# A change to a kernel

A Trainium2 kernel in raw Bass for eight cores. Each change is traced through the code before it is run; then its result is given, and at the end why.

## The inputs

From the reference program:

~~~python
kernel_name = 'mk_macaron_d1_jaxref_2048_9d6e54'
def setup_inputs(seed: int = 0):
    np.random.seed(seed)
    _w = jnp.asarray
    def _L0_attn_setup():
        import jax, jax.numpy as jnp
        import numpy as np
        EPS = 1.1920929e-07
        def _rms(x):
            return x * jax.lax.rsqrt(jnp.mean(x * x, axis=-1, keepdims=True) + EPS)
        key = jax.random.key(seed)
        k0, k1, k2, k3 = jax.random.split(key, 4)
        B, S, D, DFF = (4, 2048, 2048, 8192)
        x = jax.random.normal(k0, (B, S, D), dtype=jnp.float32)
        w_qkv = jax.random.normal(k1, (3 * D, D), dtype=jnp.float32) * 0.02
        w_swiglu = jax.random.normal(k2, (2 * DFF, D), dtype=jnp.float32) * 0.02
        w_out = jax.random.normal(k3, (D, DFF), dtype=jnp.float32) * 0.02
        return {'x': x, 'w_qkv': w_qkv, 'w_swiglu': w_swiglu, 'w_out': w_out}
    _L0_attn_in = _L0_attn_setup()
    def _L0_ffn_setup():
        import jax, jax.numpy as jnp
        import numpy as np
        NUM_EXPERTS_PER_TOK = 2
        key = jax.random.key(seed)
        k1, k2, k3, k4 = jax.random.split(key, 4)
        B, S, D, O, E = (4, 2048, 2048, 2048, 8)
        x = jax.random.normal(k1, (B, S, D), dtype=jnp.float32)
        gate_w = jax.random.normal(k2, (E, D), dtype=jnp.float32) * (1.0 / np.sqrt(D))
        expert_w = jax.random.normal(k3, (E, O, D), dtype=jnp.float32) * (1.0 / np.sqrt(D))
        expert_b = jax.random.normal(k4, (E, O), dtype=jnp.float32) * 0.01
        return {'x': x, 'gate_w': gate_w, 'expert_w': expert_w, 'expert_b': expert_b}
    _L0_ffn_in = _L0_ffn_setup()
    _d = {
        "L0_attn_x": _L0_attn_in["x"],
        "L0_attn_w_qkv": _L0_attn_in["w_qkv"],
        "L0_attn_w_swiglu": _L0_attn_in["w_swiglu"],
        "L0_attn_w_out": _L0_attn_in["w_out"],
        "L0_ffn_gate_w": _L0_ffn_in["gate_w"],
        "L0_ffn_expert_w": _L0_ffn_in["expert_w"],
        "L0_ffn_expert_b": _L0_ffn_in["expert_b"],
    }
    _x0 = _d["L0_attn_x"]
    _d["L0_attn_x"] = jax.random.normal(jax.random.fold_in(jax.random.key(seed), 1), (8, 2048, 2048), dtype=_x0.dtype)
    del _x0
    return _d
~~~

## The kernel

This version passes the check below. Parts that the changes do not touch are left out, as marked.

~~~python
import numpy as np
import ml_dtypes
import concourse.bass as bass
import concourse.mybir as mybir
from concourse.bass_utils import run_bass_kernel_spmd
from contextlib import ExitStack
F32 = mybir.dt.float32
BF16 = mybir.dt.bfloat16
I32 = mybir.dt.int32
AF = mybir.ActivationFunctionType
ALU = mybir.AluOpType
AX = mybir.AxisListType
S = 2048
DM = 2048
DFF = 8192
NE = 8
NT = S // 128
ND = DM // 128
HALF = S // 2
NTH = NT // 2
EPS_RMS = 1.1920929e-07
EPS_LN = 1e-5
N_CORES = 8
ROW_BYTES = 8192
SB_BASE = 20448
SB_LIMIT = 229344
NBLK = 39
NEVEN = 20
MINB = 1
NQ = 16
WROW = 32768 // NQ
SKIP = 1 << 20
CREV, CTHR, CTOK = 0, 8, 24
CPOS = CTOK + NT
CODD = CPOS + NBLK
CVTH = CODD + NBLK
CSLOT = CVTH + NBLK
CQ = CSLOT + NBLK
CPART = CQ + NQ
CP16 = CPART + 1
NCST = CP16 + 1
def route_constants():
    p = np.arange(128, dtype=np.float32)[:, None]
    cst = np.zeros((128, NCST), np.float32)
    cst[:, CREV:CREV + 8] = 8.0 - np.arange(8)
    cst[:, CTHR:CTHR + 16] = 128.0 * np.arange(16)
    cst[:, CTOK:CTOK + NT] = 128.0 * np.arange(NT) + p
    step = np.arange(NBLK)
    cst[:, CPOS:CPOS + NBLK] = np.where(step % 2 == 0, step // 2, -1 - step // 2)
    cst[:, CODD:CODD + NBLK] = step % 2
    cst[:, CVTH:CVTH + NBLK] = np.where(step % 2 == 0, 0, NEVEN)
    cst[:, CSLOT:CSLOT + NBLK] = step + float(NBLK) * p
    cst[:, CQ:CQ + NQ] = np.arange(NQ)
    cst[:, CPART:CPART + 1] = p
    cst[:, CP16:CP16 + 1] = float(NQ) * p
    tail = np.zeros((128, NBLK, 4), np.int32)
    tail[:, :, 0] = S + np.arange(128)[:, None]
    tail[:, :, 1] = np.array([-1.0], np.float32).view(np.int32)[0]
    return cst, tail.reshape(128, NBLK * 4)
class Sem:
    __slots__ = ("h", "n")
    def __init__(self, nc, name):
        self.h = nc.alloc_semaphore(name)
        self.n = 0
    def inc(self, instr, k=1):
        instr.then_inc(self.h, k)
        self.n += k
        return instr
def build_program():
    nc = bass.Bass("TRN2", target_bir_lowering=False)
    d = nc.dram_tensor
    x_in = d("x", [S, DM], F32, kind="ExternalInput").ap()
    wqkvT_p2 = d("wqkvT_p2", [48, 128, DM], F32, kind="ExternalInput").ap()
    wuT_blk = d("wuT_blk", [64, 128, DM], F32, kind="ExternalInput").ap()
    wgT_blk = d("wgT_blk", [64, 128, DM], F32, kind="ExternalInput").ap()
    wout_blk = d("wout_blk", [4, 4, 128, 16 * 512], F32, kind="ExternalInput").ap()
    gateT = d("gateT", [DM, NE], F32, kind="ExternalInput").ap()
    expb = d("expb", [NE, DM], F32, kind="ExternalInput").ap()
    wexp_dram = d("wexp_d", [NE * 128 * NQ, WROW], F32, kind="ExternalInput").ap()
    y_out = d("y", [S, DM], F32, kind="ExternalOutput").ap()
    xs = d("xs", [S, DM], F32, kind="Internal").ap()
    def xsp(row):
        return xs, row
    scr_r = d("scr_r", [2, NT, 128], F32, kind="Internal").ap()
    qkv_dram = d("qkvd", [3 * DM, S], F32, kind="Internal").ap()
    c_ident_bf = nc.inline_tensor(np.eye(128, dtype=ml_dtypes.bfloat16), "c_ib").ap()
    c_ident_f = nc.inline_tensor(np.eye(128, dtype=np.float32), "c_if").ap()
    c_eps = nc.inline_tensor(
        np.tile(np.array([[EPS_LN, EPS_RMS, 1e-6, 0.0]], dtype=np.float32), (128, 1)),
        "c_eps").ap()
    cst_np, tail_np = route_constants()
    c_cst = nc.inline_tensor(cst_np, "c_cst").ap()
    c_tail = nc.inline_tensor(tail_np, "c_tail").ap()
    c_tri = nc.inline_tensor(np.triu(np.ones((128, 128)), 1).astype(ml_dtypes.bfloat16), "c_tri").ap()
    def at(name, shape, dtype, offset):
        offset += SB_BASE
        per = int(np.prod(shape[1:])) * mybir.dt.size(dtype)
        assert offset + per <= SB_LIMIT, f"sbuf overflow {name}: {offset + per}"
        return nc.alloc_sbuf_tensor_at(name, list(shape), dtype, offset=offset)
    o = [0]
    def nxt(name, shape, dtype):
        per = int(np.prod(shape[1:])) * mybir.dt.size(dtype)
        off = (o[0] + 31) // 32 * 32
        t = at(name, shape, dtype, off)
        o[0] = off + per
        return t
    ident_bf = nxt("ident_bf", [128, 128], BF16)
    ident_f = nxt("ident_f", [128, 128], F32)
    ones1_f = nxt("ones1_f", [1, 128], F32)
    gateT_bf = nxt("gateT_bf", [128, ND * NE], BF16)
    expb_bf = nxt("expb_bf", [128, DM], BF16)
    tri_bf = nxt("tri_bf", [128, 128], BF16)
    ones_bf = nxt("ones_bf", [128, 128], BF16)
    cst = nxt("cst", [128, NCST], F32)
    zeros = nxt("zeros", [128, HALF], F32)
    ceps = nxt("ceps", [128, 4], F32)
    assert o[0] <= 12288, o[0]
    o[0] = 12288
    lnsc = nxt("lnsc", [128, 48], F32)
    rq_all = nxt("rq_all", [128, NT], F32)
    rk_all = nxt("rk_all", [128, NT], F32)
    rqkT = nxt("rqkT", [NT, 128], F32)
    ln_tm_off = (o[0] + 31) // 32 * 32
    ln_tm = nxt("ln_tm", [128, DM], BF16)
    o[0] += 8192
    rqh_row = at("rqh_row", [1, HALF], F32, ln_tm_off)
    rkh_row = at("rkh_row", [1, HALF], F32, ln_tm_off + 4096)
    stats_all = nxt("stats_all", [128, NT * 8 * 6], F32)
    rkb = nxt("rkb", [128, HALF], F32)
    assert o[0] <= 49152, o[0]
    R1, R2, R2B, R3 = 49152, 114688, 147456, 180224
    yT = at("yT", [128, ND * S], BF16, R1)
    lnT = at("lnT", [128, ND * S], BF16, R2)
    h_sg = at("h_sg", [128, 16 * HALF], BF16, R2)
    wob = [at(f"wob{i}", [128, 16 * 512], BF16, R2B + i * 16384) for i in range(2)]
    wst = [at(f"wst{i}", [128, ND * 128], BF16, R3 + i * 4096) for i in range(2)]
    at1 = at("at1", [128, HALF], F32, R3 + 8192)
    at2 = at("at2", [128, HALF], F32, R3 + 12288)
    at3 = at("at3", [128, HALF], F32, R3 + 16384)
    at4 = at("at4", [128, HALF], F32, R3 + 20480)
    rqb = at("rqb", [128, HALF], F32, R3 + 24576)
    silu_t = at("silu_t", [128, HALF], F32, ln_tm_off)
    tmpout = [at(f"tmpout{i}", [128, 512], F32, ln_tm_off + 4096 + i * 2048)
              for i in range(4)]
    qkv_sb = [at(f"qkvsb{i}", [128, DM], F32, R3 + 8192 + i * 8192) for i in range(2)]
    accq = at("accq", [128, DM], F32, R1)
    acck = at("acck", [128, DM], F32, R1 + 8192)
    sq_t = at("sq_t", [128, DM], F32, R1 + 16384)
    ones_col = at("ones_col", [128, 1], F32, R1 + 24576)
    sk_row = at("sk_row", [1, DM], F32, R1 + 24608)
    vstrip = [at(f"vstrip{i}", [128, 512], F32, ln_tm_off + 8192 + i * 2048)
              for i in range(2)]
    ctx = ExitStack()
    pb = [ctx.enter_context(nc.psum_tensor(f"pb{i}", [128, 512], F32)) for i in range(8)]
    def pbf(i):
        return pb[i][:].bitcast(BF16)
    sems = {}
    def S_(name):
        if name not in sems:
            sems[name] = Sem(nc, "s_" + name)
        return sems[name]
    s_x = S_("x")
    s_pe = S_("pe")
    s_ve = S_("ve")
    s_se = S_("se")
    s_ev = S_("ev")
    s_ev2 = S_("ev2")
    s_sp = S_("sp")
    s_ad = S_("ad")
    s_od = S_("od")
    s_slq = [S_("slq0"), S_("slq1"), S_("slq2"), S_("slq3")]
    s_xl2 = [S_("xl2a"), S_("xl2b"), S_("xl2c"), S_("xl2d")]
    spill_q = [[], [], [], []]
    spill_all = []
    last_tr = [None]
    s_rr = S_("rr")
    adp_sems = [S_("adp0"), S_("adp1"), S_("adp2"), S_("adp3")]
    wsets = {}
    for nm in ("A", "B", "C", "D"):
        wsets[nm] = {"ld": [S_("wl" + nm + "0"), S_("wl" + nm + "1")], "i": 0, "done": []}
    def w_stream(g, setname, buf_list, src_ap):
        ws = wsets[setname]
        i = ws["i"]
        buf = buf_list[i % 2]
        if ws.get("pre"):
            sem, val = ws["pre"].pop(0)
            g.wait_ge(sem.h, val)
        if i >= 2:
            sem, val = ws["done"][i - 2]
            g.wait_ge(sem.h, val)
        ws["ld"][i % 2].inc(g.dma_start(
            out=buf[:], in_=src_ap, max_dma_last_dim=ROW_BYTES), 16)
        ws["i"] = i + 1
        return buf
    def vedge(v, instr):
        s_ve.inc(instr)
        v.wait_ge(s_ve.h, s_ve.n)
    def sedge(e, instr):
        s_se.inc(instr)
        e.wait_ge(s_se.h, s_se.n)
    blk_ctx = nc.Block()
    blk = blk_ctx.__enter__()
    s_bar = S_("bar")
    bar_n = [0]
    def barrier():
        bar_n[0] += 1
        tgt = 5 * bar_n[0]
        for ename in ("sync", "tensor", "vector", "scalar", "gpsimd"):
            def _f(e, tgt=tgt):
                e.drain()
                e.nop().then_inc(s_bar.h, 1)
                e.wait_ge(s_bar.h, tgt)
            getattr(blk, ename)(_f)
    s_cg = S_("cg")
    @blk.vector
    def _(v):
        v.memset(ones1_f[:], 1.0)
        s_ve.inc(v.memset(zeros[:], 0.0))
        s_ve.inc(v.memset(expb_bf[:], 0.0))
        s_ve.inc(v.memset(ones_bf[:], 1.0))
    @blk.sync
    def _(sy):
        s_x.inc(sy.dma_start(out=ident_bf[:], in_=c_ident_bf[:]), 16)
        s_x.inc(sy.dma_start(out=ceps[:], in_=c_eps[:]), 16)
        s_x.inc(sy.dma_start(out=ident_f[:], in_=c_ident_f[:]), 16)
        s_x.inc(sy.dma_start(out=cst[:], in_=c_cst[:]), 16)
        s_x.inc(sy.dma_start(out=tri_bf[:], in_=c_tri[:]), 16)
        sy.wait_ge(s_x.h, s_x.n)
    @blk.gpsimd
    def _(g):
        s_cg.inc(g.dma_start(out=gateT_bf[:].rearrange("p (c e) -> p c e", e=NE),
                             in_=gateT.rearrange("(c p) e -> p c e", p=128)), 16)
        g.wait_ge(s_ve.h, 2)
        s_cg.inc(g.dma_start(out=expb_bf[0:NE, :], in_=expb), 16)
        g.wait_ge(s_cg.h, s_cg.n)
    barrier()
    s_lnt = S_("lnt")
    ln2_tm = [at(f"ln2tm{i}", [128, DM], BF16, R3 + i * 4096) for i in range(2)]
    a1f32 = [at(f"a1f{i}", [128, DM], F32, R3 + 8192 + i * 8192) for i in range(2)]
    def emit_ln_stats(srcs, sb, pre_wait=()):
        n = len(srcs)
        L = lnsc
        @blk.vector
        def _(v):
            for s_, n_ in pre_wait:
                v.wait_ge(s_.h, n_)
            for ci in range(n):
                for i in range(4):
                    ins = v.bn_stats(stats_all[:, (sb + ci) * 24 + i * 6:
                                               (sb + ci) * 24 + (i + 1) * 6],
                                     srcs[ci][:, i * 512:(i + 1) * 512])
            vedge(v, ins)
            for ci in range(n):
                ins = v.bn_aggr(L[:, 2 * (sb + ci):2 * (sb + ci) + 2],
                                stats_all[:, (sb + ci) * 24:(sb + ci) * 24 + 24])
            vedge(v, ins)
    def emit_ln_batch(srcs, dst_lnT, col_of, rms_fold, accum_rows=None,
                      sb=0, prev_tr=None, pre_wait=(), skip_stats=False,
                      src_ready=None):
        n = len(srcs)
        L = lnsc
        mean_str = L[:, 2 * sb:2 * (sb + n):2]
        var_str = L[:, 2 * sb + 1:2 * (sb + n):2]
        rsd = L[:, 16 + sb:16 + sb + n]
        scl = L[:, 24 + sb:24 + sb + n]
        bia = L[:, 32 + sb:32 + sb + n]
        tmp = L[:, 40 + sb:40 + sb + n]
        if not skip_stats:
            emit_ln_stats(srcs, sb, pre_wait=pre_wait)
        @blk.scalar
        def _(e):
            e.wait_ge(s_ve.h, s_ve.n)
            sedge(e, e.activation(rsd, var_str, AF.Ln, bias=ceps[:, 0:1]))
            sedge(e, e.activation(rsd, rsd, AF.Exp, scale=-0.5))
        if rms_fold:
            @blk.vector
            def _(v):
                v.wait_ge(s_se.h, s_se.n)
                vedge(v, v.tensor_tensor(tmp, rsd, rsd, op=ALU.mult))
                vedge(v, v.tensor_tensor(tmp, var_str, tmp, op=ALU.mult))
            @blk.scalar
            def _(e):
                e.wait_ge(s_ve.h, s_ve.n)
                sedge(e, e.activation(tmp, tmp, AF.Ln, bias=ceps[:, 1:2]))
                sedge(e, e.activation(tmp, tmp, AF.Exp, scale=-0.5))
        @blk.vector
        def _(v):
            v.wait_ge(s_se.h, s_se.n)
            if rms_fold:
                vedge(v, v.tensor_tensor(scl, rsd, tmp, op=ALU.mult))
            else:
                vedge(v, v.tensor_copy(scl, rsd))
            ins = v.scalar_tensor_tensor(bia, mean_str, -1.0, scl,
                                         op0=ALU.mult, op1=ALU.mult)
            vedge(v, ins)
        affine_se = [0] * n
        affine_ve = [0] * n
        sc_ready = s_ve.n
        ad_marks = [adp_sems[0].n, adp_sems[1].n]
        width = dst_lnT.shape[1] // ND
        def emit_affine(ci):
            @blk.scalar
            def _(e):
                e.wait_ge(s_ve.h, sc_ready)
                if src_ready is not None:
                    e.wait_ge(src_ready[ci][0].h, src_ready[ci][1])
                if ci >= 2:
                    e.wait_ge(s_pe.h, tr_done[ci - 2])
                elif prev_tr is not None:
                    e.wait_ge(s_pe.h, prev_tr[ci])
                ins = e.activation(ln2_tm[ci % 2][:], srcs[ci][:], AF.Identity,
                                   bias=L[:, 32 + sb + ci:33 + sb + ci],
                                   scale=L[:, 24 + sb + ci:25 + sb + ci])
                s_se.inc(ins)
            affine_se[ci] = s_se.n
            if accum_rows is not None:
                @blk.vector
                def _(v):
                    if src_ready is not None:
                        v.wait_ge(src_ready[ci][0].h, src_ready[ci][1])
                    v.wait_ge(adp_sems[ci % 2].h, ad_marks[ci % 2])
                    ins = v.tensor_scalar(a1f32[ci % 2][:], srcs[ci][:],
                                          L[:, 24 + sb + ci:25 + sb + ci],
                                          L[:, 32 + sb + ci:33 + sb + ci],
                                          op0=ALU.mult, op1=ALU.add)
                    vedge(v, ins)
            affine_ve[ci] = s_ve.n
        tr_done = [0] * n
        emit_affine(0)
        for ci in range(n):
            col = col_of(ci)
            @blk.tensor
            def _(t):
                t.wait_ge(s_se.h, affine_se[ci])
                t.wait_ge(s_lnt.h, s_lnt.n)
                for h8 in range(2):
                    bank = 6 + h8
                    for i in range(8):
                        dt = h8 * 8 + i
                        ins = t.transpose(pbf(bank)[:, i * 128:(i + 1) * 128],
                                          ln2_tm[ci % 2][:, dt * 128:(dt + 1) * 128],
                                          ident_bf[:])
                    s_pe.inc(ins)
            tr_done[ci] = s_pe.n
            if accum_rows is not None:
                @blk.gpsimd
                def _(g):
                    g.wait_ge(s_ve.h, affine_ve[ci])
                    tgt_, r_ = xsp(accum_rows + ci * 128)
                    ins = g.dma_start(out=tgt_[r_:r_ + 128, :],
                                      in_=a1f32[ci % 2][:], accum_op=ALU.add)
                    adp_sems[ci % 2].inc(ins, 16)
                ad_marks[ci % 2] = adp_sems[ci % 2].n
            if ci + 1 < n:
                emit_affine(ci + 1)
            @blk.vector
            def _(v):
                for h8 in range(2):
                    v.wait_ge(s_pe.h, tr_done[ci] - 1 + h8)
                    bank = 6 + h8
                    src = pbf(bank)[:, 0:1024].rearrange("p (b i) -> p b i", b=8)
                    dsts = dst_lnT[:].rearrange("p (dt w) -> p dt w", dt=ND)[
                        :, h8 * 8:(h8 + 1) * 8, col:col + 128]
                    ins = v.tensor_copy(dsts, src)
                s_lnt.inc(ins)
                v.wait_ge(s_lnt.h, s_lnt.n)
        emit_ln_batch.last_affine = list(zip(affine_se, affine_ve))
        return tr_done
    MOE = 12288
    W_OFF = MOE
    YSB_OFF = W_OFF + 131072
    XROW_OFF = YSB_OFF + 16384
    XGT_OFF = XROW_OFF + 3 * 4096
    SEL_OFF = XGT_OFF + 8192
    WIDX_OFF = SEL_OFF + NBLK * 256
    SM_OFF = WIDX_OFF + NBLK * NQ * 4
    wexp = [at(f"wexp{i}", [128, 32768], BF16, W_OFF + i * 65536) for i in range(2)]
    ysb = [at(f"ysb{i}", [128, DM], F32, YSB_OFF + i * 8192) for i in range(2)]
    xrow = [at(f"xrow{i}", [128, DM], BF16, XROW_OFF + i * 4096) for i in range(3)]
    xgT = [at(f"xgT{i}", [128, DM], BF16, XGT_OFF + i * 4096) for i in range(2)]
    selT = at("selT", [128, NBLK * 128], BF16, SEL_OFF)
    widx = at("widx", [128, NBLK * NQ], I32, WIDX_OFF)
    xst = [at(f"xst{i}", [128, DM], F32, YSB_OFF + i * 8192) for i in range(3)]
    lnTc = [at(f"lnTc{i}", [128, DM], BF16, XGT_OFF + i * 4096) for i in range(2)]
    lnc = [at(f"lnc{i}", [128, DM], BF16, SEL_OFF + i * 4096) for i in range(3)]
    lnd = d("lnd", [S + 128, DM], BF16, kind="Internal").ap()
    lst = d("lst", [128 * NBLK, 4], I32, kind="Internal").ap()
    sm = [SM_OFF]
    def small(name, n, dtype):
        t = at(name, [128, n], dtype, sm[0])
        sm[0] += (n * mybir.dt.size(dtype) + 31) // 32 * 32
        return t
    bst = [small(f"bst{i}", 24, F32) for i in range(2)]
    mv = small("mv", 2 * NT, F32)
    rs = small("rs", NT, F32)
    nbias = small("nbias", NT, F32)
    nmean = small("nmean", NT, F32)
    lg = small("lg", 128, F32)
    lg2 = small("lg2", 128, F32)
    eqm = small("eqm", 128, F32)
    oh1 = small("oh1", 128, F32)
    oh2 = small("oh2", 128, F32)
    mx1 = small("mx1", NT, F32)
    mx2 = small("mx2", NT, F32)
    fr1 = small("fr1", NT, F32)
    fr2 = small("fr2", NT, F32)
    gex = small("gex", NT, F32)
    gw1 = small("gw1", NT, F32)
    gw2 = small("gw2", NT, F32)
    hotb = small("hotb", 128, BF16)
    totc = small("totc", 128, F32)
    cumc = small("cumc", 128, F32)
    exc = small("exc", 128, F32)
    cnt = small("cnt", NE, F32)
    cmp16 = small("cmp16", 128, F32)
    nbk = small("nbk", NE, F32)
    bend = small("bend", NE, F32)
    offe = small("offe", NE, F32)
    slv = small("slv", 128, F32)
    slf = small("slf", 2 * NT, F32)
    sli = small("sli", 2 * NT, I32)
    cmpg = small("cmpg", NBLK * NE, F32)
    eob = small("eob", NBLK, F32)
    posb = small("posb", NBLK, F32)
    use_e = small("use_e", NBLK, F32)
    new_e = small("new_e", NBLK, F32)
    uend = small("uend", 1, F32)
    sblk = small("sblk", 2 * NT, F32)
    sodd = small("sodd", 2 * NT, F32)
    sloc = small("sloc", 2 * NT, F32)
    wbase = small("wbase", NBLK, F32)
    slq = small("slq", 2 * NT, I32)
    tails = small("tails", 4 * NT, F32)
    metas = small("metas", 4 * NBLK, F32)
    gateb = small("gateb", NBLK, F32)
    assert sm[0] + SB_BASE <= SB_LIMIT, sm[0]
    def v3(t, n, dtype=None):
        return t[:].rearrange("p (a b) -> p a b", b=n)
    def emit_moe(tag, src, dst):
        s_xl = [S_(f"{tag}xl{i}") for i in range(3)]
        s_sto = [S_(f"{tag}sto{i}") for i in range(3)]
        s_tail = S_(tag + "tail")
        s_stat = S_(tag + "stat")
        s_rs = S_(tag + "rs")
        s_ln = S_(tag + "ln")
        s_tp = S_(tag + "tp")
        s_tcp = S_(tag + "tcp")
        s_lg = S_(tag + "lg")
        s_d = S_(tag + "d")
        s_hot = S_(tag + "hot")
        s_gx = S_(tag + "gx")
        s_ge = S_(tag + "ge")
        s_pre = S_(tag + "pre")
        s_slot = S_(tag + "slot")
        s_route = S_(tag + "route")
        s_sc = S_(tag + "sc")
        s_lst = [S_(f"{tag}lst{i}") for i in range(3)]
        s_pad = S_(tag + "pad")
        s_met = S_(tag + "met")
        s_xr = [S_(f"{tag}xr{i}") for i in range(3)]
        s_bt = S_(tag + "bt")
        s_xg = S_(tag + "xg")
        s_mm = S_(tag + "mm")
        s_meta = S_(tag + "meta")
        s_ea = S_(tag + "ea")
        s_ed = S_(tag + "ed")
        s_sa = [S_(f"{tag}sa{i}") for i in range(2)]
        s_w01 = [S_(f"{tag}wp{i}") for i in range(4)] + [S_(f"{tag}wq{i}") for i in range(4)]
        s_w = [[S_(f"{tag}w{i}_{j}") for j in range(4)] for i in range(2)]
        def mm_count(b):
            return 4 * (b + 1)
        @blk.sync
        def _(sy):
            s_tail.inc(sy.dma_start(out=lst.rearrange("(p b) w -> p (b w)", p=128), in_=c_tail), 16)
            for c in range(NT):
                if c >= 3:
                    sy.wait_ge(s_ln.h, c - 2)
                    sy.wait_ge(s_sto[c % 3].h, 16 * (c // 3))
                s_xl[c % 3].inc(sy.dma_start(
                    out=xst[c % 3][:], in_=src[c * 128:(c + 1) * 128, :]), 16)
                if c >= 1:
                    sy.wait_ge(s_ln.h, c)
                    s_lst[(c - 1) % 3].inc(sy.dma_start(
                        out=lnd[(c - 1) * 128:c * 128, :], in_=lnc[(c - 1) % 3][:]), 16)
            sy.wait_ge(s_ln.h, NT)
            s_lst[(NT - 1) % 3].inc(sy.dma_start(
                out=lnd[S - 128:S, :], in_=lnc[(NT - 1) % 3][:]), 16)
            s_pad.inc(sy.dma_start(out=lnd[S:S + 128, :].bitcast(F32), in_=zeros[:]), 16)
            sy.wait_ge(s_sc.h, 16 * 2 * NT)
            s_met.inc(sy.dma_start(out=metas[:].bitcast(I32),
                                   in_=lst.rearrange("(p b) w -> p (b w)", p=128)), 16)
            for i in range(2):
                sy.wait_ge(s_sa[i].h, 16 * ((NBLK + 1 - i) // 2))
        @blk.scalar
        def _(e):
            for c in range(NT):
                e.wait_ge(s_xl[c % 3].h, 16 * (c // 3 + 1))
                s_sto[c % 3].inc(e.dma_start(
                    out=dst[c * 128:(c + 1) * 128, :], in_=xst[c % 3][:]), 16)
                e.wait_ge(s_stat.h, c + 1)
                s_rs.inc(e.activation(rs[:, c:c + 1], mv[:, 2 * c + 1:2 * c + 2], AF.Ln,
                                      bias=ceps[:, 0:1]))
                e.wait_ge(s_rs.h, s_rs.n)
                s_rs.inc(e.activation(rs[:, c:c + 1], rs[:, c:c + 1], AF.Exp, scale=-0.5))
                e.wait_ge(s_rs.h, s_rs.n)
                s_rs.inc(e.activation(nbias[:, c:c + 1], nmean[:, c:c + 1], AF.Copy,
                                      scale=rs[:, c:c + 1]))
                e.wait_ge(s_rs.h, s_rs.n)
                if c >= 3:
                    e.wait_ge(s_lst[c % 3].h, 16 * (c // 3))
                    e.wait_ge(s_tp.h, 2 * (c - 2))
                s_ln.inc(e.activation(lnc[c % 3][:], xst[c % 3][:],
                                      AF.Identity, bias=nbias[:, c:c + 1],
                                      scale=rs[:, c:c + 1]))
            e.wait_ge(s_gx.h, 1)
            s_ge.inc(e.activation(gex[:], gex[:], AF.Exp))
            for b in range(NBLK):
                for ot in range(2):
                    e.wait_ge(s_mm.h, 4 * b + ot + 1)
                    if b == 0 and ot == 0:
                        e.wait_ge(s_meta.h, 1)
                    if ot == 0:
                        if b >= 2:
                            e.wait_ge(s_sa[b % 2].h, 16 * (b // 2))
                    s_ea.inc(e.activation(ysb[b % 2][:, ot * 512:(ot + 1) * 512],
                                          pb[(4 * b + ot) % 6][:], AF.Copy,
                                          scale=gateb[:, b:b + 1]))
        @blk.tensor
        def _(t):
            def logits(c):
                t.wait_ge(s_tcp.h, 2 * (c + 1))
                for dt in range(ND):
                    ins = t.matmul(pb[5][:, c * 8:(c + 1) * 8],
                                   lnTc[c % 2][:, dt * 128:(dt + 1) * 128],
                                   gateT_bf[:, dt * 8:(dt + 1) * 8],
                                   start=(dt == 0), stop=(dt == ND - 1))
                s_lg_pe.inc(ins)
            s_lg_pe = S_(tag + "lgpe")
            for c in range(NT):
                t.wait_ge(s_ln.h, c + 1)
                if c >= 2:
                    t.wait_ge(s_tcp.h, 2 * (c - 1))
                for h in range(2):
                    for i in range(8):
                        dt = h * 8 + i
                        ins = t.transpose(pbf(2 * (c % 2) + h)[:, i * 128:(i + 1) * 128],
                                          lnc[c % 3][:, dt * 128:(dt + 1) * 128],
                                          ident_bf[:])
                    s_tp.inc(ins)
                if c >= 1:
                    logits(c - 1)
            logits(NT - 1)
            t.wait_ge(s_hot.h, 1)
            t.matmul(pb[4][:, 0:128], tri_bf[:], hotb[:], start=True, stop=True)
            s_pre.inc(t.matmul(pb[4][:, 128:256], ones_bf[:], hotb[:], start=True, stop=True))
            def block_transposes(b):
                t.wait_ge(s_xr[b % 3].h, 16 * (b // 3 + 1))
                if b >= 1:
                    t.wait_ge(s_xg.h, 2 * b)
                for h in range(2):
                    for i in range(8):
                        dt = h * 8 + i
                        ins = t.transpose(pbf(6 + h)[:, i * 128:(i + 1) * 128],
                                          xrow[b % 3][:, dt * 128:(dt + 1) * 128],
                                          ident_bf[:])
                    s_bt.inc(ins)
            block_transposes(0)
            t.wait_ge(s_route.h, 1)
            for b in range(NBLK):
                t.wait_ge(s_xg.h, 2 * (b + 1))
                wbuf = wexp[b % 2]
                for ot in range(4):
                    i = 4 * b + ot
                    if b < 2:
                        t.wait_ge(s_w01[4 * b + ot].h, 16)
                    else:
                        t.wait_ge(s_w[b % 2][ot].h, 4 * NQ * (b // 2))
                    if i >= 6:
                        bb, oo = divmod(i - 6, 4)
# ... lines 580 to 594 left out
        def _(v):
            def after(ins):
                s_d.inc(ins)
                v.wait_ge(s_d.h, s_d.n)
            def copy_chunk(c):
                for h in range(2):
                    v.wait_ge(s_tp.h, 2 * c + h + 1)
                    s_tcp.inc(v.tensor_copy(lnTc[c % 2][:, h * 1024:(h + 1) * 1024],
                                            pbf(2 * (c % 2) + h)[:, 0:1024]))
# ... lines 604 to 624 left out
            def bc(t):
                return t[:].unsqueeze(2).to_broadcast([128, NT, 8])
# ... lines 627 to 709 left out
            after(v.tensor_scalar(use_e[:], use_e[:], -float(SKIP), float(SKIP),
                                  op0=ALU.mult, op1=ALU.add))
            after(v.tensor_scalar(wbase[:], eob[:], 128.0 * NQ, cst[:, CP16:CP16 + 1],
                                  op0=ALU.mult, op1=ALU.add))
            after(v.tensor_tensor(use_e[:], use_e[:], wbase[:], op=ALU.add))
            s_route.inc(v.tensor_tensor(
                v3(widx, NQ), use_e[:].unsqueeze(2).to_broadcast([128, NBLK, NQ]),
                cst[:, CQ:CQ + NQ].unsqueeze(1).to_broadcast([128, NBLK, NQ]), op=ALU.add))
            v.wait_ge(s_met.h, 16)
            met_3 = v3(metas, 4)
# ... lines 720 to 746 left out
        def _(g):
            row_cap = g.to_reg(NBLK * 128 - 1)
            tok_cap = g.to_reg(S - 1)
            lnd_cap = g.to_reg(S + 127)
            wrow_cap = g.to_reg(NE * 128 * NQ - 1)
            tok_i = v3(metas, 4).bitcast(I32)
            g.wait_ge(s_ln.h, 6)
            for par, ex in ((0, 0), (1, NE - 1)):
                for q in range(4):
                    s_w01[4 * par + q].inc(g.dma_start(
                        out=wexp[par][:, q * 8192:(q + 1) * 8192],
                        in_=wexp_dram[ex * 128 * NQ:(ex + 1) * 128 * NQ, :].rearrange(
                            "(p q) w -> p (q w)", q=NQ)[:, q * 8192:(q + 1) * 8192],
                        max_dma_last_dim=ROW_BYTES), 16)
            g.wait_ge(s_slot.h, 1)
# ... lines 762 to 774 left out
            def gather_rows(b):
                if b >= 3:
                    g.wait_ge(s_bt.h, 2 * (b - 2))
                s_xr[b % 3].inc(g.indirect_dma_start(
                    out=xrow[b % 3][:], out_offset=None, in_=lnd,
                    in_offset=bass.IndirectOffsetOnAxis(ap=tok_i[:, b, 0:1], axis=0),
                    bounds_check=lnd_cap, oob_is_err=True), 16)
            def add_rows(b):
                g.wait_ge(s_ea.h, 2 * (b + 1))
                g.wait_ge(s_ed.h, 2 * (b + 1))
                if b >= 1:
                    g.wait_ge(s_sa[(b - 1) % 2].h, 16 * ((b - 1) // 2 + 1))
                s_sa[b % 2].inc(g.indirect_dma_start(
                    out=dst, out_offset=bass.IndirectOffsetOnAxis(ap=tok_i[:, b, 0:1], axis=0),
                    in_=ysb[b % 2][:], in_offset=None,
                    bounds_check=tok_cap, oob_is_err=False, compute_op=ALU.add), 16)
# ... lines 791 to 793 left out
            for b in range(NBLK):
                for ot in range(4):
                    g.wait_ge(s_mm.h, 4 * b + ot + 1)
                    if b + 2 < NBLK:
                        for q in range(ot * NQ // 4, (ot + 1) * NQ // 4):
                            col = (b + 2) * NQ + q
                            s_w[b % 2][ot].inc(g.indirect_dma_start(
                                out=wexp[b % 2][:, q * WROW:(q + 1) * WROW], out_offset=None,
# ... lines 802 to 859 left out
    def a3_chain(half, fc, v_in_at2=False):
        SUBW = 512
# ... lines 862 to 901 left out
        def _(v):
            for s in range(2):
                v.wait_ge(s_qld2[s].h, qld[s])
                m_d1[s] = mv(v.tensor_tensor(at1[:, cs[s]], at1[:, cs[s]],
                                             rkb[:, cs[s]], op=ALU.mult))
                m_d3[s] = mv(v.tensor_tensor(at3[:, cs[s]], at3[:, cs[s]],
                                             rqb[:, cs[s]], op=ALU.mult))
        @blk.scalar
        def _(e):
            for s in range(2):
                e.wait_ge(s_ve.h, m_d1[s])
                m_s1[s] = ms(e.activation(at1[:, cs[s]], at1[:, cs[s]], AF.Exp))
                e.wait_ge(s_ve.h, m_d3[s])
                mtmp = ms(e.activation(at3[:, cs[s]], at3[:, cs[s]], AF.Exp,
                                       scale=-1.0))
                e.wait_ge(s_se.h, mtmp)
                m_s3[s] = ms(e.activation(at3[:, cs[s]], at3[:, cs[s]],
                                          AF.Ln, bias=1.0))
# ... lines 920 to 939 left out
        def _(e):
            for s in range(2):
                e.wait_ge(s_ve.h, m_c4[s])
                m_s4[s] = ms(e.activation(at4[:, cs[s]], at4[:, cs[s]],
                                          AF.Ln, bias=ceps[:, 2:3]))
# ... lines 945 to 961 left out
        def _(e):
            for s in range(2):
                e.wait_ge(s_ve.h, m_d5[s])
                m_s5[s] = ms(e.activation(at3[:, cs[s]], at3[:, cs[s]],
                                          AF.Exp, scale=-1.0))
        @blk.vector
        def _(v):
            for s in range(2):
                v.wait_ge(s_se.h, m_s5[s])
                v.wait_ge(s_ve.h, m_c6[s])
                m_d7[s] = mv(v.tensor_tensor(
                    yT[:, fc * S + half * HALF + s * SUBW:
                       fc * S + half * HALF + (s + 1) * SUBW],
                    at1[:, cs[s]], at3[:, cs[s]], op=ALU.mult))
# ... lines 976 to 980 left out
        def _(sy):
            sy.wait_ge(s_rr.h, s_rr.n)
            flat0 = scr_r[0].rearrange("a b -> (a b)").unsqueeze(0)
            flat1 = scr_r[1].rearrange("a b -> (a b)").unsqueeze(0)
            sy.dma_start(out=rqh_row[:], in_=flat0[:, half * HALF:(half + 1) * HALF])\
                .then_inc(s_x.h, 16)
            s_x.n += 16
            sy.dma_start(out=rkh_row[:], in_=flat1[:, half * HALF:(half + 1) * HALF])\
                .then_inc(s_x.h, 16)
            s_x.n += 16
# ... lines 991 to 1006 left out
        def _(v):
            v.wait_ge(s_pe.h, s_pe.n)
            v.tensor_copy(rqb[:, 0:512], pb[0][:])
            v.tensor_copy(rqb[:, 512:1024], pb[1][:])
            v.tensor_copy(rkb[:, 0:512], pb[2][:])
            ins = v.tensor_copy(rkb[:, 512:1024], pb[3][:])
            s_ev.inc(ins)
            v.wait_ge(s_ev.h, s_ev.n)
# ... lines 1015 to 1022 left out
        def _(v):
            for sp_ in adp_sems:
                v.wait_ge(sp_.h, sp_.n)
            v.memset(accq[:], 0.0)
            v.memset(acck[:], 0.0)
            v.memset(ones_col[:], 1.0)
            v.memset(carry_kv, 0.0)
            vedge(v, v.memset(carry_w, 0.0))
        def qkv_chunk(i, jc, do_sq):
            @blk.gpsimd
            def _(g):
                w_stream(g, "C", wst, wqkvT_p2[jc])
# ... lines 1035 to 1059 left out
                def _(v):
                    v.wait_ge(s_qw[i % 2].h, s_qw[i % 2].n)
                    for ni in range(4):
                        v.wait_ge(s_pe.h, pe_b + ni + 1)
                        ins = v.tensor_copy(qkv_sb[i % 2][:, ni * 512:(ni + 1) * 512],
                                            pb[banks[ni]][:])
                        s_ev.inc(ins)
                    v.wait_ge(s_ev.h, s_ev.n)
                ev_t = s_ev.n
                @blk.sync
                def _(sy):
                    sy.wait_ge(s_ev.h, ev_t)
                    ins = sy.dma_start(out=qkv_dram[jc * 128:(jc + 1) * 128, :],
                                       in_=qkv_sb[i % 2][:])
                    s_qw[i % 2].inc(ins, 16)
                @blk.scalar
                def _(e):
                    e.wait_ge(s_ev.h, ev_t)
                    e.wait_ge(s_ve.h, s_ve.n)
                    sedge(e, e.activation(sq_t[:], qkv_sb[i % 2][:], AF.Square))
                @blk.vector
                def _(v):
                    v.wait_ge(s_se.h, s_se.n)
                    vedge(v, v.tensor_tensor(do_sq, do_sq, sq_t[:], op=ALU.add))
# ... lines 1084 to 1087 left out
                def _(e):
                    for s_, n_ in part1_qw:
                        e.wait_ge(s_.h, n_)
                    for ni in range(2):
                        e.wait_ge(s_ve.h, d6w[ni])
                        e.wait_ge(s_pe.h, pe_b + ni + 1)
                        ins = e.activation(at2[:, ni * 512:(ni + 1) * 512],
                                           pb[banks[ni]][:], AF.Copy)
                        s_ev2.inc(ins)
                        ev_at2[ni] = s_ev2.n
                @blk.scalar
                def _(e):
                    e.wait_ge(s_pe.h, pe_b + 3)
                    e.wait_ge(qw_now[0][0].h, qw_now[0][1])
                    ins = e.activation(vstrip[0][:], pb[banks[2]][:], AF.Copy)
                    s_ev2.inc(ins)
                ev2_t = s_ev2.n
                @blk.vector
                def _(v):
                    v.wait_ge(s_pe.h, pe_b + 4)
                    v.wait_ge(qw_now[1][0].h, qw_now[1][1])
                    ins = v.tensor_copy(vstrip[1][:], pb[banks[3]][:])
                    s_ev.inc(ins)
                ev_t = s_ev.n
                @blk.sync
                def _(sy):
                    sy.wait_ge(s_ev2.h, ev2_t)
                    sy.wait_ge(s_ev.h, ev_t)
                    ins = sy.dma_start(
                        out=qkv_dram[jc * 128:(jc + 1) * 128, HALF:HALF + 512],
                        in_=vstrip[0][:])
                    s_qw[0].inc(ins, 16)
                    ins = sy.dma_start(
                        out=qkv_dram[jc * 128:(jc + 1) * 128, HALF + 512:S],
                        in_=vstrip[1][:])
                    s_qw[1].inc(ins, 16)
# ... lines 1124 to 1135 left out
        def _(t):
            t.wait_ge(s_ve.h, s_ve.n)
            t.wait_ge(s_ev.h, s_ev.n)
            t.wait_ge(s_ev2.h, s_ev2.n)
            t.wait_ge(s_se.h, s_se.n)
            for w_, acc in ((0, accq), (1, acck)):
                for ni in range(4):
                    ins = t.matmul(pb[w_ * 4 + ni][0:1, :], ones_col[:],
                                   acc[:, ni * 512:(ni + 1) * 512],
                                   start=True, stop=True)
                    s_pe.inc(ins)
# ... lines 1147 to 1162 left out
        def _(sy):
            sy.wait_ge(s_se.h, se_t)
            sy.dma_start(out=scr_r[0].rearrange("b c -> (b c)").unsqueeze(0),
                         in_=sq_t[0:1, 0:DM]).then_inc(s_rr.h, 16)
            s_rr.n += 16
            ins = sy.dma_start(out=scr_r[1].rearrange("b c -> (b c)").unsqueeze(0),
                               in_=sk_row[0:1, 0:DM])
            s_rr.inc(ins, 16)
# ... lines 1171 to 1182 left out
    def emit_a3h1_hook(mi):
        a3_chain(1, mi)
        if mi == ND - 1:
            a3_done_ve[1] = s_ve.n
            yT_ready_ve[1] = s_ve.n
# ... lines 1188 to 1198 left out
        def flush_one():
            if pending:
                pending.pop(0)()
# ... lines 1202 to 1214 left out
                        def _(g):
                            w_stream(g, "C", wst,
                                     src_blk[m])
# ... lines 1218 to 1248 left out
                    def _(e):
                        e.wait_ge(s_pe.h, pe_g)
                        e.wait_ge(s_swh.h, swh_base + mi)
                        e.activation(silu_t[:, 0:512], pb[bg[0]][:], AF.Silu)
                        sedge(e, e.activation(silu_t[:, 512:1024], pb[bg[1]][:], AF.Silu))
                    @blk.vector
                    def _(v):
                        v.wait_ge(s_se.h, s_se.n)
                        v.wait_ge(s_pe.h, pe_u)
                        col = mi * HALF
                        v.tensor_tensor(h_sg[:, col:col + 512], pb[bu[0]][:],
                                        silu_t[:, 0:512], op=ALU.mult)
                        ins = v.tensor_tensor(h_sg[:, col + 512:col + 1024], pb[bu[1]][:],
                                              silu_t[:, 512:1024], op=ALU.mult)
                        s_swh.inc(ins)
                        v.wait_ge(s_swh.h, s_swh.n)
# ... lines 1265 to 1269 left out
                    def _(g):
                        if nD_blocks[0] < 2:
                            for sp_ in s_qw:
                                g.wait_ge(sp_.h, sp_.n)
                            g.wait_ge(s_ve.h, a3_done_ve[0])
                        nD_blocks[0] += 1
                        w_stream(g, "D", wob,
                                 wout_blk[sg, oq])
# ... lines 1278 to 1306 left out
                    def _(v):
                        for tc in range(NTH):
                            j = tc % 4
                            v.wait_ge(s_pe.h, pe_base + tc + 1)
                            if j in tm_need:
                                p_, cnt = tm_need[j]
                                v.wait_ge(s_adp[p_].h, cnt * 16)
                            ins = v.tensor_copy(tmpout[j][:], pb[6 + tc % 2][:])
                            s_opv.inc(ins)
                            planned[j] += 1
                            tm_need[j] = (j, planned[j])
                    def mk_accum(opv_base=opv_base, half=half, sg=sg, oq=oq):
                        def emit():
                            @blk.gpsimd
                            def _(g):
                                for tc in range(NTH):
                                    g.wait_ge(s_opv.h, opv_base + tc + 1)
                                    tgt_, r_ = xsp(half * HALF + tc * 128)
                                    ins = g.dma_start(
                                        out=tgt_[r_:r_ + 128,
                                                 oq * 512:(oq + 1) * 512],
                                        in_=tmpout[tc % 4][:], accum_op=ALU.add)
                                    s_adp[tc % 4].inc(ins, 16)
# ... lines 1330 to 1339 left out
    def _(sy):
        for s_ in adp_sems:
            sy.wait_ge(s_.h, s_.n)
# ... lines 1343 to 1347 left out
def np_split_inputs(inputs):
# ... lines 1349 to 1355 left out
    def col_tiles(w, n):
        k = w.shape[1] // 128
        return np.ascontiguousarray(
            w.reshape(n, 128, k, 128).transpose(0, 3, 2, 1)).reshape(n, 128, k * 128)
    shared = {
# ... lines 1361 to 1367 left out
        "wexp_d": np.ascontiguousarray(
            exp_w.reshape(NE, 4, 512, 16, 128).transpose(0, 4, 1, 3, 2)).reshape(NE * 128 * NQ, WROW),
    }
    return [dict(shared, x=np.ascontiguousarray(x[c])) for c in range(N_CORES)]
def kernel(**inputs):
    in_maps = np_split_inputs(inputs)
    nc = build_program()
    res = run_bass_kernel_spmd(nc, in_maps, core_ids=list(range(N_CORES)))
    return np.stack([np.asarray(r["y"], dtype=np.float32) for r in res.results], axis=0)
~~~

## The check

Each version is built for the chip and then run in the instruction-level simulator with its race detector on. The run must end, and the outputs must be finite and agree with the reference within bounds. A version can fail by a data race, a semaphore race, a deadlock, NaN or inf, wrong values, a read of memory that it has not written, or a refusal by the build. The simulator fills memory that was never written with NaN and refuses most reads of bytes that still belong to an earlier tile. The race detector takes semaphore waits and drains, with what follows from them, as order. Queue order serves between TensorE's matmuls and transposes, except in the row-tile case below; on another engine it does not order a compute instruction's write after an earlier compute instruction's read, whatever the distance. It also counts as data races, when nothing orders them, two engines on one PSUM bank and 32-partition quadrant, reads included; two matmuls from different row tiles of one tiling mode into one bank and quadrant; and two Pool instructions in which different Q7 cores both read or both write the same 16 partitions, the cores being counted from each operand's start partition. A wait on an engine's compute instruction covers its earlier compute instructions. Most reads of SBUF or PSUM bytes last written under another tensor's name are refused, padding included.

## Change 1, to the kernel above

~~~diff
--- before.py
+++ after.py
@@ -27,7 +27,7 @@
 NBLK = 39
 NEVEN = 20
 MINB = 1
-NQ = 16
+NQ = 4
 WROW = 32768 // NQ
 SKIP = 1 << 20
 CREV, CTHR, CTOK = 0, 8, 24
@@ -373,7 +373,7 @@
     XGT_OFF = XROW_OFF + 3 * 4096
     SEL_OFF = XGT_OFF + 8192
     WIDX_OFF = SEL_OFF + NBLK * 256
-    SM_OFF = WIDX_OFF + NBLK * NQ * 4
+    SM_OFF = max(SEL_OFF + 12288, (WIDX_OFF + NBLK * NQ * 4 + 31) // 32 * 32)
     wexp = [at(f"wexp{i}", [128, 32768], BF16, W_OFF + i * 65536) for i in range(2)]
     ysb = [at(f"ysb{i}", [128, DM], F32, YSB_OFF + i * 8192) for i in range(2)]
     xrow = [at(f"xrow{i}", [128, DM], BF16, XROW_OFF + i * 4096) for i in range(3)]
~~~

### Trace

1. The hunks.
   - Hunk 1 sets `NQ` from 16 to 4. `WROW` becomes 8192. It touches `cst` (its columns, `NCST`), the shape of `wexp_dram`, `widx`, the preload split, the gather loop and the `s_w` wait.
   - Hunk 2 moves `SM_OFF`, the base of every `small(...)` tensor, to `max(SEL_OFF + 12288, ...)`.

2. Constants. `CPOS`=40, `CODD`=79, `CVTH`=118, `CSLOT`=157, `CQ`=196, `CPART`=200, `CP16`=201, `NCST`=202 (214 before). `route_constants` fills `CQ:CQ+4` with 0..3 and `CP16` with 4p. The device tensor `cst` and `c_cst` both take `NCST`, so the load shapes agree. `cst` shrinks by 48 bytes, `nxt` rounds to 32, and `o[0]` is reset to 12288 afterwards. Nothing beyond `ceps` moves.

3. Do the row indices still match the DRAM layout? The host reshapes to `(NE * 128 * NQ, WROW)` = [4096, 8192]. Each (expert, partition) owns 32768 elements, hence 4 rows, at row e·512 + 4p + q. On the chip, `wbase` = eob·128·4 + 4p, and `widx` adds `cst[:, CQ:CQ + NQ]`. For e=7, p=127, q=3 the index is 3584+508+3 = 4095, which equals `wrow_cap`. Skipped steps add 2^20, above the cap; the sum stays below 2^24 and so is exact in fp32. The layout agrees.

4. Preload. `"(p q) w -> p (q w)"` with q=4 gives [128, 32768] for rows ex·512 to (ex+1)·512. The slice `q * 8192:(q + 1) * 8192` is exactly one row per partition. The four `s_w01` counts stay 16 each.

5. Gather loop, `range(ot * NQ // 4, (ot + 1) * NQ // 4)`. ot=0 gives q=0 and ot=3 gives q=3, one DMA each. The destination for ot=1 is columns 8192..16383, the same quarter that four 2048-wide gathers covered before. So the guard `g.wait_ge(s_mm.h, 4 * b + ot + 1)` protects the same bytes. At b=0, `col` is 8 to 11; at b=18 it is 80 to 83; at b=36 it is 152 to 155, within the 156 columns of `widx`.

6. Can the wait be met, and only in full? The wait is `4 * NQ * (b // 2)` = 16·(b//2). Each `s_w[par][ot]` now gets one increment of 16 per refill: b=2 waits 16 after one, b=20 waits 160 after ten, b=38 waits 304 after nineteen (source b=0,2,...,36). A refill of the slot follows the matmuls that waited on the previous one, so an early increment of a later gather cannot fill in for an earlier one.

7. Is a longer gather legal? A row is 32 KiB of fp32 source and 16 KiB of bf16 destination. The cast runs on the GpSimd queue, as the Trainium skill requires for casting DMAs. There are fewer descriptors than before. The tail of this call is left out, and the skill states no limit that 32 KiB breaks.

8. Addresses. `SEL_OFF` = 12288+131072+16384+12288+8192 = 180224. `WIDX_OFF` = 190208. `widx` takes 624 bytes, ending at 190832, rounded to 190848. `SEL_OFF + 12288` = 192512, so `SM_OFF` = 192512 (192704 before). All small tensors move down 192 bytes, so the limit assert has more room.

9. Do small tensors hit `lnc`? `lnc[2]` covers 188416 to 192512, and `bst[0]` starts at 192512: they touch without overlap. Without the `max`, 190848 would have put `bst` and `mv` inside `lnc[2]` while the LN loop still used it. That suspicion ends at the `max`.

10. `widx` against `lnc[2]`. It lies wholly inside `lnc[2]`, as its first 2304 bytes did earlier. The readers are the chunk-14 transpose and the `lst` store. Transpose, `logits`, then `s_pre` order the first. The store's wait on the vector or gather side is in lines left out; the write now covers a subset of the earlier bytes, by the same instruction, so no new pair of accesses arises. `widx` is written whole by `s_route`'s instruction, so no stale `lnc` bytes are read under its name.

11. Other phases. `at2` also begins at 192512; its first 192 bytes used to meet the tail of `widx` and now meet `bst[0]` and `bst[1]`. The phase boundary lies in unseen lines, but `at2` already overlapped the small tensors behind that tail.

12. Weighing. No fault emerged. The riskiest new accesses are the 8192-wide indirect gathers, closed by the per-quarter `s_mm` guard and the wait scaling with `NQ`; next is `bst` beside `lnc[2]`, closed by `max(SEL_OFF + 12288, ...)`. What remains is an unseen use of the old quarter count or a builder limit on the gather row. The forecast is a pass.

Verdict before the run: it passes the check (chance of passing: 85 in 100).

### Result

The version passed the check. It also gave the right result on a Trainium2 chip.

## Why change 1 passed

A near version failed with a data race:

~~~text
RaceCondition: Single-core race (core 0)
WRITE(bst1_158) without proper synchronization with prior op WRITE(lnc2_156) which is Activation instruction #15, but this WRITE is only synchronized with Activation instructions through #10.
Prior Instruction I-315 : ACT Activation out=[dt.bfloat16@lnc2_156_set:[[2048, 128], [1, 2048]]] in=[dt.float32@xst2_151_set:[[2048, 128], [1, 2048]], dt.float32@nbias_161_set+2:[[16, 128], [1, 1]], dt.float32@rs_160_set+2:[[16, 128], [1, 1]], 0] func=ActivationFunctionType.Identity  update:S[s_fln]++1
Current Instruction I-4968 : DVE BNStats out=[dt.float32@bst1_158_set:[[24, 128], [1, 6]]] in=[dt.float32@xst0_149_set:[[2048, 128], [1, 512]]] 
~~~

From that version to this one:

~~~diff
--- before.py
+++ after.py
@@ -374,5 +374,5 @@
     SEL_OFF = XGT_OFF + 8192
     WIDX_OFF = SEL_OFF + NBLK * 256
-    SM_OFF = (WIDX_OFF + NBLK * NQ * 4 + 31) // 32 * 32
+    SM_OFF = max(SEL_OFF + 12288, (WIDX_OFF + NBLK * NQ * 4 + 31) // 32 * 32)
     wexp = [at(f"wexp{i}", [128, 32768], BF16, W_OFF + i * 65536) for i in range(2)]
     ysb = [at(f"ysb{i}", [128, DM], F32, YSB_OFF + i * 8192) for i in range(2)]
~~~

The shrink in `NQ` could most easily have broken the memory map. `SM_OFF` used to be the end of `widx`: 190208 + 39·16·4 = 192704, past the end of `lnc[2]` at 188416 + 4096 = 192512. With `NQ = 4`, `widx` ends at 190832, which rounds to 190848, inside `lnc[2]`. `max(SEL_OFF + 12288, ...)` lifts the base back to 192512, exactly where `lnc[2]` ends.

The near version lacked only that `max`. `bst[0]` then took 190848 and `bst[1]` 190944 to 191040, both within `lnc[2]`. The message names that pair: the DVE BNStats write of `bst1` (I-4968, reading `xst0`) and the ACT Identity write of `lnc2` (I-315, with `nbias` and `rs` at column 2, so chunk 2). The BNStats is likely chunk 3's. It was ordered only through Activation #10, and the write is #15. The deciding rule comes from the message: two engines' writes to the same bytes need a wait between them. The kernel before the change was protected by the longer `widx`, not by a semaphore.

The gathers hold as well: each fills one quarter behind `g.wait_ge(s_mm.h, 4 * b + ot + 1)`, and `4 * NQ * (b // 2)` scales with one increment of 16 per refill.

The trace in hindsight. The forecast was right. Step 9 decided it: it named 190848 as the base without the `max` and `bst` inside `lnc[2]` as the fault, which the near version's run shows for `bst1`. No step's conclusion is false, but two steps are misworded. Step 4 speaks of four `s_w01` counts, while `s_w01` holds eight semaphores, four for each buffer, each counted to 16. Step 10's "`lst` store" is the store of `lnc[2]` into `lnd`, counted on `s_lst`; `lst` is another tensor. Recounted: `NCST` 202, top index 4095, last wait 304 after nineteen refills, `WIDX_OFF` 190208, overlap 2304 bytes before the change.

Step 7's "There are fewer descriptors than before" is a guess, since the end of the gather call is left out. Step 10 (the store's wait) and step 11 (the phase boundary) rested on left-out lines. The pass and the correct chip result settle that 8192-element gather rows are accepted and work here, and that no unseen line broke on the old quarter count.

To carry over. When a constant shrinks a buffer whose end is the base of the next region, recompute that base against every other tensor laid over the same range, since the old length may have been the only thing keeping two live buffers apart.
